# A change to a kernel

A Trainium2 kernel in raw Bass. Each change is traced through the code before it is run; then its result is given, and at the end why.

## The inputs

The reference program's inputs, by name, type and shape:

~~~text
x: float32 [6250, 256]
src: int32 [206250]
dst: int32 [206250]
edge_weight1: float32 [206250, 1]
L0_gnn_Wq: float32 [256, 256]
L0_gnn_bq: float32 [256]
L0_gnn_Wk: float32 [256, 256]
L0_gnn_bk: float32 [256]
L0_gnn_Wv: float32 [256, 256]
L0_gnn_bv: float32 [256]
L0_gnn_Wo: float32 [256, 256]
L0_gnn_bo: float32 [256]
L0_mix_w_qkv: float32 [1536, 256]
L0_mix_w_out: float32 [256, 512]
L0_mix_b_out: float32 [256]
L0_ffn_gate_w: float32 [256, 8]
L0_ffn_gate_b: float32 [8]
L0_ffn_w1: float32 [8, 256, 1024]
L0_ffn_b1: float32 [8, 1024]
L0_ffn_w2: float32 [8, 1024, 256]
L0_ffn_b2: float32 [8, 256]
~~~

## The kernel

This version passes the check below. Parts that the changes do not touch are left out, as marked.

~~~python
import concourse.bass as bass
from concourse import mybir
from contextlib import ExitStack
N = 6250
NT = 49
NP = NT * 128
E = 206250
NB = 1612
NBP = 1664
EP = NBP * 128
D = 256
H = 8
# ... lines 13 to 23 left out
BATCHES = ((0, 1), (1, 2), (2, 4), (4, 6), (6, 7))
AHEAD = 35
MIX = 16
FIRST_Q = 13
Q_TURNS = 6
AUX = 8
# ... lines 30 to 37 stand in the diff
class Sem:
    def __init__(self, handle):
        self.h = handle
        self.n = 0
    def inc(self, ins, k=1):
        ins.then_inc(self.h, k)
        self.n += k
        return (self, self.n)
class Waits:
    def __init__(self):
        self.seen = {}
    def __call__(self, eng, *tokens):
        for tok in tokens:
            if tok is None:
# ... lines 52 to 54 left out
            if self.seen.get(key, 0) < v:
                eng.wait_ge(s.h, v)
                self.seen[key] = v
def gps_layer_kernel(nc, x, src, dst, wall, ball, wmix, wqm, wout, wo, bo, b_out, gate_w, gate_b, w1, b1, w2, b2, out):
# ... lines 59 to 67 left out
    V, S, T, G, Y = nc.vector, nc.scalar, nc.tensor, nc.gpsimd, nc.sync
    ctx = ExitStack()
    with ctx:
        sems = {}
        def sem(name):
            sems[name] = Sem(ctx.enter_context(nc.semaphore(name)))
            return sems[name]
        A = ctx.enter_context(nc.sbuf_tensor("arena", [128, 53008 - WIDE], f32))
        with nc.sbuf_tensor("lead0", [128, 11776], f32) as _, nc.sbuf_tensor("row_halves", [128, 1024], f32r) as HX, \
                nc.sbuf_tensor("lead1", [128, 3200], f32) as _, nc.sbuf_tensor("front_halves", [128, 4352], f32r) as HF, \
                nc.sbuf_tensor("lead2", [128, 9792], f32) as _, nc.sbuf_tensor("rear_halves", [128, 2496], f32r) as HB:
            pass
        with nc.sbuf_tensor("halves", [128, WIDE], f32r) as HL:
# ... lines 81 to 83 left out
        def take(n):
            top[0] += n
            assert top[0] <= 53008 - WIDE, top[0]
            return A[:, top[0] - n:top[0]]
        def r3(ap, b):
            return ap.rearrange("p (a b) -> p a b", b=b)
        def dram(name, shape, dt=f32):
            return nc.dram_tensor(name, shape, dt, kind="Internal").ap()
        ps = [ctx.enter_context(nc.psum_tensor(f"ps{i}", [128, 512], f32)) for i in range(8)]
        kv_d = dram("kv_d", [NP, ROW])
        q_d = dram("q_d", [NP, QI])
        dst_d = dram("dst_d", [NBP, 128], i32)
        src_d = dram("src_d", [NBP, 128], i32)
# ... lines 97 to 100 left out
        sv, sa, sp, sg = sem("sv"), sem("sa"), sem("sp"), sem("sg")
        wait = Waits()
        def v(ins):
            return sv.inc(ins)
        def a(ins):
            return sa.inc(ins)
        def g(ins):
            return sg.inc(ins)
        def dma(eng, o, i, s, **kw):
            return s.inc(eng.dma_start(o, i, **kw), 16)
        def product(o, pairs, first=True, last=True):
            for i, (l, r) in enumerate(pairs):
# ... lines 113 to 115 left out
        R1 = R12[:, 0:50 * QI]
        R2 = R12[:, 50 * QI:WIDE]
        R3 = take(3848 + TW * (CH + 2) // 2)
        IDX = R12[:, WIDE - 3200:WIDE]
        xnT = R0.rearrange("p (t k n) -> p t k n", k=2, n=128)
# ... lines 121 to 123 left out
        iota = take(128)
# ... lines 125 to 131 left out
        nodeid = take(50)
# ... lines 133 to 141 left out
        ixb = [take(J).bitcast(i32) for _ in range(RING)]
        alpha = [take(8) for _ in range(RING)]
        permc = take(1).bitcast(i32)
        S_sb = take(8 * (J + 2))
        means = [take(256) for _ in range(2)]
# ... lines 147 to 151 left out
        rin = take(8)
        pre = [512]
        def temp(n):
            pre[0] += n
            assert pre[0] <= 2048
            return R3[:, pre[0] - n:pre[0]]
# ... lines 158 to 164 stand in the diff
        S.preload_act_table_set("natural_log_exp_and_others")
        t_c = g(G.memset(ident, 0.0))
        t_c1 = g(G.memset(tri, 1.0))
        t_c2 = g(G.memset(ones, 1.0))
        wait(G, t_c2)
        t_id = g(G.affine_select(out=ident, in_=ident, compare_op=ALU.not_equal, fill=1.0, base=0,
                                 pattern=[[-1, 128]], channel_multiplier=1))
        t_tri = g(G.affine_select(out=tri, in_=tri, compare_op=ALU.is_gt, fill=0.0, base=0,
                                  pattern=[[1, 128]], channel_multiplier=-1))
        io_i = sml[0].bitcast(i32)
        t_io = g(G.iota(R3[:, 0:128].bitcast(i32), pattern=[[1, 128]], base=0, channel_multiplier=0))
        t_nd = g(G.iota(io_i[:, 0:50], pattern=[[1, 50]], base=0, channel_multiplier=NT))
        g(G.iota(tokid, pattern=[[128, 50]], base=0, channel_multiplier=1))
        t_pp = g(G.iota(io_i[:, 50:51], pattern=[[0, 1]], base=0, channel_multiplier=1))
        wait(V, t_pp, t_tri, t_id)
        v(V.tensor_copy(iota, R3[:, 0:128].bitcast(i32)))
        v(V.tensor_copy(nodeid, io_i[:, 0:50]))
        t_tn = v(V.tensor_copy(trib, tri))
        v(V.tensor_copy(onesb, ones))
        v(V.memset(epsc, EPS))
        t_k = v(V.tensor_copy(e0, io_i[:, 50:51]))
        wait(V, t_k)
        v(V.tensor_scalar(out=valid, in0=e0, scalar1=float(N - 48 * 128), scalar2=None, op0=ALU.is_lt))
        v(V.tensor_scalar(out=e1, in0=e0, scalar1=1.0, scalar2=None, op0=ALU.is_equal))
# ... lines 189 to 194 stand in the diff
        def load_x(grp, q=Y):
            b = grp % 3
            if grp < 6:
                r = x[grp * 896:(grp + 1) * 896, :].rearrange("(t p) d -> p t d", p=128)
                return dma(q, xbuf[b], r, s_x[b])
            r = x[grp * 896:grp * 896 + 768, :].rearrange("(t p) d -> p t d", p=128)
            dma(q, xbuf[b][:, 0:6, :], r, s_x[b])
            return dma(q, xbuf[b][0:N - 48 * 128, 6, :], x[48 * 128:N, :], s_x[b])
        t_x = {0: load_x(0, S)}
        s_w = sem("s_w")
# ... lines 205 to 209 left out
        dma(S, W, kpart(wall), s_w)
        t_w = dma(S, bal, row(ball).to_broadcast([128, 768]), s_w)
        t_x[1] = load_x(1, S)
        s_pad, s_ed, s_fi = sem("s_pad"), sem("s_ed"), sem("s_fi")
# ... lines 214 to 218 left out
        wait(G, g(G.memset(blank, 0.0)))
        t_em = g(G.memset(r3(blank, HR)[:, :, 256].bitcast(i32), 1 << 20))
        flat = lambda d: d.rearrange("a b -> (a b)")
        npad = EP - E
        dma(Y, flat(dst_d)[0:E].rearrange("(a b) -> a b", b=825), dst.rearrange("(a b) -> a b", b=825), s_ed)
        wait(Y, t_b)
        dma(Y, flat(dst_d)[E:E + 86].rearrange("(a b) -> a b", a=1), bigi[0:1, 0:86], s_ed)
        t_ed = dma(Y, dst_d[NB:NBP, :], bigi[0:NBP - NB, :], s_ed)
        assert E + 86 == NB * 128
        firsts = temp(13)
        fi_i = temp(13).bitcast(i32)
        wait(Y, t_ed)
        t_fi = dma(Y, fi_i, dst_d.rearrange("(a p) j -> p a j", p=128)[:, :, 0], s_fi, allow_slow_non_contiguous=True)
        t_x[2] = load_x(2)
        s_w2 = sem("s_w2")
        dma(Y, wmx, kpart(wmix), s_w2)
        dma(Y, wo_s, kpart(wo), s_w2)
        dma(Y, gw, kpart(gate_w), s_w2)
        dma(Y, gbias, row(gate_b).to_broadcast([128, 8]), s_w2)
        t_w2 = (s_w2, s_w2.n)
        s_pz = sem("s_pz")
        dma(Y, flat(src_d)[0:E].rearrange("(a b) -> a b", b=825), src.rearrange("(a b) -> a b", b=825), s_pz)
        wait(Y, t_z)
        dma(Y, flat(src_d)[E:E + 86].rearrange("(a b) -> a b", a=1), zero[0:1, 0:86].bitcast(i32), s_pz)
        t_src = dma(Y, src_d[NB:NBP, :], zero[0:NBP - NB, 0:128].bitcast(i32), s_pz)
        st = take(42)
        mv = take(14)
        rs, nmr = take(7), temp(7)
# ... lines 247 to 252 left out
        def inverse_root(o, i, eps=None):
            wait(S, a(S.activation(o, i, ACT.Ln, bias=epsc if eps is None else eps)))
            return a(S.activation(o, o, ACT.Exp, scale=-0.5))
        def root(n):
            wait(S, (sv, sv.n))
            return inverse_root(rs[:, 0:n], r3(mv, 2)[:, 0:n, 1])
        def center(xt, i, o=None):
            wait(V, (sv, sv.n))
            o = xt if o is None else o
            return v(V.tensor_scalar(out=o[:, i, :], in0=xt[:, i, :], scalar1=mv[:, 2 * i:2 * i + 1],
                                     scalar2=rs[:, i:i + 1], op0=ALU.subtract, op1=ALU.mult))
# ... lines 264 to 270 left out
        t_n = {(0, 6): norm(xbuf[0], 7)}
# ... lines 272 to 276 left out
        cnt, below = temp(50), temp(1)
# ... lines 278 to 288 left out
        t = v(V.tensor_tensor(hi, hi, over, ALU.subtract))
        wait(V, t)
        t = v(V.scalar_tensor_tensor(out=lo, in0=hi, scalar=-float(NT), in1=firsts, op0=ALU.mult, op1=ALU.add))
        v(V.tensor_tensor(oneH, iota.unsqueeze(1).to_broadcast([128, NB13, 128]), hi.unsqueeze(2).to_broadcast([128, NB13, 128]), ALU.is_equal))
        wait(V, t)
        t = v(V.tensor_tensor(oneL, iota[:, 0:NT].unsqueeze(1).to_broadcast([128, NB13, NT]),
                              lo.unsqueeze(2).to_broadcast([128, NB13, NT]), ALU.is_equal))
# ... lines 296 to 298 left out
        t_hist = sp.inc(m)
        t = v(V.memset(cnt[:, 0:1], 0.0))
        wait(V, t_hist)
        t = v(V.tensor_copy(cnt[:, 1:50], ps[5][:, 0:NT]))
        wait(V, t)
        t = v(V.tensor_tensor_scan(R1[:, 1280:1330], cnt, cnt, 0.0, ALU.add, ALU.bypass))
        wait(T, t, t_tri)
        t_below = sp.inc(T.matmul(ps[5][:, 64:65], tri, R1[:, 1329:1330], start=True, stop=True))
# ... lines 307 to 309 left out
        t_cnt = v(V.tensor_scalar(out=cnt, in0=R1[:, 1280:1330], scalar1=below, scalar2=None, op0=ALU.add))
        blk = temp(50)
        blki = temp(50).bitcast(i32)
        rows = R1[:, 2 * NBP:2 * NBP + 6400].bitcast(i32).rearrange("p (t j) -> p t j", j=128)
        less = r3(R1[:, 0:3200].bitcast(bf16), 128)
        fine, rp, deg = temp(50), temp(50), temp(50)
        OHf = R1[:, 0:3136].bitcast(bf16)
        OHc = r3(OHf, 128)
        of_rank = r3(R1[:, 9600:10112], 128)
        rankf = temp(50)
        low = r3(R1[:, 3840:10112], 128)
        high = r3(R1[:, 10660:10660 + 13 * NT], NT)
        spreadv = [R1[:, o:o + 1911].rearrange("p (t c n) -> p t c n", c=3, n=NT) for o in (0, 1920)]
# ... lines 323 to 329 stand in the diff
        def pump(n=1):
# ... lines 331 to 382 stand in the diff
            v(V.tensor_copy(vals[:, :, 2], deg[:, 0:NT]))
            wait(V, (sv, sv.n))
            t = v(V.tensor_scalar(out=fine[:, 0:NT], in0=deg[:, 0:NT], scalar1=-1.0, scalar2=127.0, op0=ALU.mult, op1=ALU.add))
            wait(V, t)
            t = v(V.tensor_scalar(out=fine[:, 0:NT], in0=fine[:, 0:NT], scalar1=0.0, scalar2=None, op0=ALU.max))
# ... lines 388 to 394 stand in the diff
            for c in range(NT):
                m = T.matmul(ps[5][:, c:c + 1], OHc[:, c, :], onesb[:, 0:1], start=True, stop=True)
                if c == NT // 2:
                    sp.inc(m)
                    yield
            t_size = sp.inc(m)
            yield
            yield
# ... lines 403 to 407 left out
            v(V.tensor_tensor(part_f[:, 0:NT], start_[:, 0:NT], part_f[:, 0:NT], ALU.subtract))
            wait(T, t)
            t_base = sp.inc(T.matmul(ps[7][:, 0:1], tri, start_[:, NT - 1:NT], start=True, stop=True))
            yield
            yield
# ... lines 413 to 417 left out
            yield
            made, read = {}, {}
            for q in range(14):
                if q < 13:
                    b = ps[5 + 2 * (q % 2)]
                    wait(T, read.get(q - 2))
                    for i in range(min(4, NT - 4 * q)):
                        c = 4 * q + i
                        T.matmul(b[:, i * 128:(i + 1) * 128], start_[:, c:c + 1].to_broadcast([128, 128]), ident, start=True, stop=False)
                        m = T.matmul(b[:, i * 128:(i + 1) * 128], trib, OHc[:, c, :], start=False, stop=True)
                    made[q] = sp.inc(m)
                if q >= 1:
                    u = q - 1
                    wait(V, made[u], t)
                    for c in range(4 * u, min(4 * u + 4, NT)):
                        i = c - 4 * u
                        t = read[u] = v(V.scalar_tensor_tensor(out=of_rank[:, i, :], in0=ps[5 + 2 * (u % 2)][:, i * 128:(i + 1) * 128], scalar=1.0,
                                                               in1=OHc[:, c, :], op0=ALU.mult, op1=ALU.mult, accum_out=rankf[:, c:c + 1]))
                yield
            wait(V, t)
            v(V.tensor_copy(rank[:, 0:NT], rankf[:, 0:NT]))
            wait(V, (sv, sv.n))
            v(V.tensor_scalar(out=part_i[:, 0:NT], in0=rank[:, 0:NT], scalar1=7, scalar2=None, op0=ALU.arith_shift_right))
            wait(V, (sv, sv.n))
            v(V.tensor_copy(part_f[:, 0:NT], part_i[:, 0:NT]))
            wait(V, (sv, sv.n))
            t = v(V.scalar_tensor_tensor(out=rest[:, 0:NT], in0=part_f[:, 0:NT], scalar=-128.0, in1=rankf[:, 0:NT], op0=ALU.mult, op1=ALU.add))
# ... lines 445 to 451 stand in the diff
            def spread_values(q):
                c0, c1 = QUARTERS[q]
# ... lines 454 to 460 stand in the diff
                                                 vals[:, c0:c1, :].unsqueeze(3).to_broadcast([128, n, 3, NT]), ALU.mult))
                yield
            def place(q):
                c0, c1 = QUARTERS[q]
                c1 = min(c1, NT)
                wait(T, spread_to[q])
                for c in range(c0, c1):
                    m = T.matmul(sorted_[:, 0:3 * NT], low[:, c, :], spreadv[q % 2][:, c - c0, :, :].rearrange("p c n -> p (c n)"),
                                 start=(c == 0), stop=(c == NT - 1))
                    if c - c0 == (c1 - c0) // 2:
                        sp.inc(m)
                        yield
                found[q] = sp.inc(m)
            spread_to = {}
            for q in range(5):
                if q < 4:
                    yield from spread_values(q)
                if q > 0:
                    yield from place(q - 1)
                    yield
            yield
            yield
            yield from tables(found[3], r3(sorted_[:, 0:3 * NT], NT))
# ... lines 484 to 490 stand in the diff
        ind = temp(CH)
        nth = R3[:, 32:32 + CH]
        nrow, last_, few = R3[0:1, 2560:2560 + CH], R3[0:1, 2976:2976 + CH + 4], R3[0:1, 3400:3400 + NT]
        spot = R3[0:1, 2048:2048 + CH]
        tabC = R3[0:1, 3848:3848 + TW * (CH + 2) // 2].bitcast(i16).rearrange("p (c w) -> p c w", w=TW)
        tabF = R3[0:1, 3848:3848 + TW * (CH + 2) // 2].bitcast(u16)
        t_rg = [None]
        def tables(t_tb, digit):
# ... lines 499 to 507 left out
            while not t_kv:
                yield
            assert t_own_
            wait(V, t_hz, *t_own_, *t_kv)
            t_q49 = v(V.memset(qi[:, NT, :], 0.0))
            wait(G, t_q49, t_ds, *t_own_, *t_kv)
            for c in range(FIRST_Q):
                (s_q0 if c < RING else s_q).inc(G.indirect_dma_start(out=qi[:, c, :], out_offset=None, in_=q_d,
                                                                     in_offset=bass.IndirectOffsetOnAxis(ap=permS[:, c:c + 1], axis=0)), 16)
            yield
            wait(T, t_ds)
            t = sp.inc(T.transpose(ps[5][0:50, 0:128], degS, ident))
            yield
            yield
# ... lines 522 to 539 left out
            t = sp.inc(T.matmul(ps[5][0:50, 192:193], tri[0:50, 0:50], mxd[0:50, 5:6], start=True, stop=True))
            t_i = v(V.tensor_copy(nth[:, 0:128], iota))
            for i in range(1, 3):
                n_ = min(128, CH - 128 * i)
                t_i = v(V.tensor_scalar(out=nth[:, 128 * i:128 * i + n_], in0=iota[:, 0:n_], scalar1=128.0 * i, scalar2=None, op0=ALU.add))
            t_z_ = v(V.memset(nsl, 0))
            yield
            yield
# ... lines 548 to 552 left out
            v(V.scalar_tensor_tensor(out=cf[:, 0:1], in0=pf, scalar=-8.0, in1=mxd[0:50, 6:7], op0=ALU.mult, op1=ALU.subtract))
# ... lines 554 to 561 left out
            t = v(V.scalar_tensor_tensor(out=ind[0:50, :], in0=nth[0:50, :], scalar=pe, in1=ind[0:50, :], op0=ALU.is_ge, op1=ALU.subtract))
            wait(T, t)
            made_ = []
            for i in range(3):
                made_.append(sp.inc(T.matmul(ps[5 + i][0:1, 0:CH], cf[:, i:i + 1], ind[0:50, :], start=True, stop=True)))
# ... lines 567 to 570 left out
            yield
            yield
# ... lines 573 to 575 left out
            made_.append(sp.inc(T.matmul(ps[5][0:1, 0:CH], cf[:, 3:4], ind[0:50, :], start=True, stop=True)))
# ... lines 577 to 583 left out
            yield
            wait(V, t, made_[2])
            v(V.tensor_scalar(out=tabC[:, 1:CH + 1, 1], in0=spot, scalar1=float(MB) / BLK, scalar2=None, op0=ALU.mult))
            v(V.tensor_scalar(out=tabC[:, 0:CH - 1, 3], in0=ps[7][0:1, 1:CH], scalar1=float(QI // BLK), scalar2=None, op0=ALU.mult))
            t = v(V.tensor_scalar(out=spot, in0=spot, scalar1=256.0, scalar2=None, op0=ALU.add))
            wait(V, t, made_[3])
            v(V.scalar_tensor_tensor(out=tabC[:, 0:CH - RING, 4], in0=ps[7][0:1, RING:CH], scalar=float(QI // BLK - 1),
                                     in1=spot[:, RING:CH], op0=ALU.mult, op1=ALU.add))
            t_f6 = v(V.scalar_tensor_tensor(out=mtmp[0:1, 58:58 + RING], in0=ps[7][0:1, 0:RING], scalar=float(QI // BLK - 1),
# ... lines 593 to 596 left out
            yield
# ... lines 598 to 604 left out
            yield
# ... lines 606 to 614 left out
            yield
            wait(V, t_hz)
            v(V.memset(maskT[:, :, :, J], 0.0))
            t_nch = v(V.tensor_tensor(maskT[:, :, :, 0:J],
                                      r3(iota[:, 0:BLK], J).unsqueeze(1).to_broadcast([128, NT + 1, BLK // J, J]),
                                      degS.unsqueeze(2).unsqueeze(3).to_broadcast([128, NT + 1, BLK // J, J]), ALU.is_ge))
# ... lines 621 to 625 left out
        v(V.tensor_scalar(out=W[:, :, 512:768], in0=W[:, :, 512:768], scalar1=32.0 ** -0.5, scalar2=None, op0=ALU.mult))
        t_bl = v(V.tensor_scalar(out=bal[:, 512:768], in0=bal[:, 512:768], scalar1=32.0 ** -0.5, scalar2=None, op0=ALU.mult))
        wh, wl = r3(HB[:, 0:1536], 768), r3(HF[:, 0:1536], 768)
        wait(S, t_bl)
        t_wh = a(S.activation(wh, W, ACT.Copy))
        wait(V, t_wh, t_bl)
        t_W = v(V.tensor_tensor(wl, W, wh.bitcast(f32), ALU.subtract))
# ... lines 633 to 637 left out
        s_st = [sem(f"s_st{i}") for i in range(3)]
        xq = [r3(HX[:, 512 * i:512 + 512 * i], 256) for i in range(2)]
        t_lo, t_mm = {}, {}
        t_st = [None] * 3
        t_ev = {}
        t_xT = {}
# ... lines 644 to 652 left out
        def center_s(xt, i, t_nm):
            wait(S, t_nm)
            return a(S.activation(xt[:, i, :], xt[:, i, :], ACT.Identity, bias=nmr[:, i:i + 1], scale=rs[:, i:i + 1]))
        s_xn = sem("s_xn")
        t_nm = {}
        s_hz = sem("s_hz")
        empty = blank
        for grp in range(7):
            for j in range(7):
                t = grp * 7 + j
                if grp > 0 and j + 2 < 7:
                    t_n[grp, j + 2] = center_s(xbuf[grp % 3], j + 2, t_nm[grp])
                if grp + 1 < 7 and j in (2, 3, 4):
                    wait(V, t_x[grp + 1])
                    spread(xbuf[(grp + 1) % 3], range(0, 2) if j == 2 else range(2, 4) if j == 3 else range(4, 7))
                if grp + 1 < 7 and j == 5:
                    wait(V, t_n[grp, 6])
                    t_sq_ = root(7)
                if grp + 1 < 7 and j == 6:
                    wait(V, t_sq_)
# ... lines 673 to 689 stand in the diff
                    tiles = [t - 1]
                else:
                    tiles = []
                if t == NT - 1:
                    tiles.append(t)
                for u in tiles:
                    b0, b1_ = ps[2 * (u % 2)], ps[2 * (u % 2) + 1]
                    wait(T, t_lo[u], t_bias.get(u - 2), t_W)
                    for b_, c0, n in ((b0, 0, 512), (b1_, 512, 256)):
# ... lines 699 to 705 stand in the diff
                    t_bias[u] = v(V.tensor_tensor(stage[u % 3][:, 520:776], b1_[:, 0:256], bal[:, 512:768], ALU.add))
                    wait(Y, t_bias[u])
                    dma(Y, kv_d[u * 128:(u + 1) * 128, :], stage[u % 3][:, 0:ROW], s_st[u % 3])
                    t_st[u % 3] = dma(Y, q_d[u * 128:(u + 1) * 128, 0:256], stage[u % 3][:, ROW:ROW + 256], s_st[u % 3])
                    if 16 <= u < 32:
                        i = u - 16
                        wait(Y, t_em)
# ... lines 713 to 718 stand in the diff
            if grp + 3 < 7:
                if grp + 3 == 6:
                    wait(V, t_tp[grp * 7 + 6])
                    wait(Y, v(V.memset(xbuf[0][:, 6, :], 0.0)))
                wait(Y, t_tp[grp * 7 + 6])
# ... lines 724 to 731 stand in the diff
        wait(V, (s_xn, s_xn.n), t_wm)
        V.memset(st[:, 16:17], 64 * EPS)
        t_wm = v(V.tensor_tensor(W0.rearrange("p k (g d) -> p (k g) d", d=64), wmx.rearrange("p k (g d) -> p (k g) d", d=64),
                                 mean.unsqueeze(2).to_broadcast([128, 32, 64]), ALU.subtract))
        e_fr = sem("e_fr").h
        def grant(n, *tokens):
            wait(T, *tokens)
            for _ in range(n):
# ... lines 740 to 745 left out
        slow, kvs, q_row, o_row = prod[:, 0:256], prod[:, 256:256 + ROW], prod[:, 776:776 + QI], prod[:, 1096:1352]
# ... lines 747 to 754 left out
        xw_ = [r3(b, 128) for b in (R0[:, 10368:10624], R0[:, 10624:10880], R1[:, NT * QI:NT * QI + 256])]
# ... lines 756 to 773 left out
        def esem(n):
            return sem("e_" + n).h
# ... lines 776 to 787 left out
        assert FIRST_Q + RING * Q_TURNS == NT
        s_ag = sem("s_ag")
# ... lines 790 to 792 left out
        s_x2 = [sem(f"s_x2_{i}") for i in range(7)]
        s_we = [sem("s_we0"), sem("s_we1")]
# ... lines 795 to 800 left out
        def attention_in(grp):
            t_x2[grp] = dma(Y, XH[:, tiles_of(grp), 0:256], at_d[grp * 896:grp * 896 + 896, :].rearrange("(t p) d -> p t d", p=128), s_x2[grp])
        def base_in(grp):
            n_, r0, c0 = (7 if grp < 6 else 6), grp * 896 + 128, place(7 * grp)
            t_x2[grp] = dma(Y, XH[:, c0:c0 + n_, 256:512], base_d[r0:r0 + 128 * n_, :].rearrange("(t p) d -> p t d", p=128), s_x2[grp])
            if grp == 6:
                t_x2[grp] = dma(Y, XH[:, place(48), 256:512], base_d[0:128, :], s_x2[grp])
        loop = ExitStack()
        block = loop.enter_context(nc.Block())
        def regs(e, pre, names, init):
            out_ = []
            for n, i in zip(names, init):
                r = e.alloc_register(pre + n)
                e.reg_mov(r, i)
                out_.append(r)
# ... lines 816 to 819 left out
        def aligned(e, kind, end, hint=False):
            return nc.Fori(0, end, engines=(kind,))
        def rounds(e, pre, body, step, between, aux=AUX, kind=None, early=None):
            def turns(end, hint=False):
                return aligned(e, kind, end, hint) if kind is not None else e.Fori(0, end)
            (cnt_,) = regs(e, pre, ["cnt"], [1])
            e.reg_load(cnt_, nsl[0:1, 62:63])
            e.reg_add(cnt_, cnt_, -(MIX + 2 + AUX))
            if early is not None:
# ... lines 829 to 834 left out
            with turns(MIX if early is None else MIX - 1 - Q_TURNS, True):
# ... lines 836 to 847 left out
        def late_tiles(e, ns, tl, tile):
            e.reg_mov(tl, 0)
            e.reg_load(ns, nsl[0:1, 0:1])
            with e.While(lambda: val(e, ns) > 0):
# ... lines 852 to 854 left out
                e.reg_load(ns, nsl[0:1, bass.ds(val(e, tl, NT), 1)])
# ... lines 856 to 860 left out
        def _(e):
            p, u, bs, last = regs(e, "y_", ["p", "u", "bs", "last"], [0, 0, 0, 0])
            def tile_in(k):
                e.dma_start(xm[k], xn_d[bass.ds(val(e, u, 47 * 128), 128), :]).then_inc(e_x[k], 16)
                e.dma_start(xr[k], x[bass.ds(val(e, u, 47 * 128), 128), :]).then_inc(e_x[k], 16)
                e.reg_add(u, u, 128)
            e.wait_ge(sv.h, t_rg[0][1])
            e.wait_ge(s_q0.h, s_q0.n)
            for k in range(RING):
                e.reg_load(p, nsl[0:1, 52 + k:53 + k])
                e.dma_start(ixb[k], ixf[:, bass.ds(val(e, p, NT * QI + 320 - J), J)]).then_inc(e_i0, 16)
# ... lines 872 to 878 left out
            def mix_in(i):
                e.dma_start(xw_[i], xn_d[bass.ds(val(e, w, 47 * 128), 128), :].rearrange("p (k n) -> p k n", n=128)).then_inc(e_xw[i], 16)
# ... lines 881 to 913 left out
            s_we[0].inc(e.dma_start(w1r, kpart(w1[0])), 16)
# ... lines 915 to 920 left out
        def _(e):
# ... lines 922 to 926 left out
            def body(k):
# ... lines 928 to 934 left out
                def fetch(j):
                    e.indirect_dma_start(out=kvb[k][:, j, :], out_offset=None, in_=kv_d,
                                         in_offset=bass.IndirectOffsetOnAxis(ap=ixb[k][:, j:j + 1], axis=0)).then_inc(e_arr[k], 16)
# ... lines 938 to 972 left out
            for c in range(FIRST_Q, NT):
                k = (c - FIRST_Q) % RING
                body(k)
                e.indirect_dma_start(out=qi[:, c, :], out_offset=None, in_=q_d,
                                     in_offset=bass.IndirectOffsetOnAxis(ap=permS[:, c:c + 1], axis=0)).then_inc(e_qt[k], 16)
# ... lines 978 to 980 left out
            for c in range(NT):
                e.wait_ge(e_ao, c + 2)
                e.indirect_dma_start(out=at_d, out_offset=bass.IndirectOffsetOnAxis(ap=permS[:, c:c + 1], axis=0),
                                     in_=qs[:, c, :], in_offset=None).then_inc(s_ag.h, 16)
            late_tiles(e, ns, tl, late_tile)
        @block.scalar
        def _(e):
# ... lines 988 to 995 left out
            e.wait_ge(s_q.h, s_q.n)
            e.wait_ge(s_q0.h, s_q0.n)
            e.activation(q_ps, qsf[:, 0:256], ACT.Copy).then_inc(e_q, 1)
            e.wait_ge(e_n0, 1)
            def tile_end():
                with e.If_eq(f_, 1):
                    e.reg_add(tp, tp, 1)
                    e.wait_ge(e_tp, tp)
                    e.activation(aT, r3(ps[6][:, 0:256], 128), ACT.Copy).then_inc(e_at, 1)
                    e.wait_ge(e_wo, tp)
                    e.activation(qsf[:, bass.ds(val(e, o_at, NT * QI), 256)], ps[6][:, 256:512], ACT.Copy).then_inc(e_ao, 1)
                    e.reg_add(o_at, o_at, QI)
            def base_out(k):
# ... lines 1009 to 1011 left out
                e.activation(xm[k], base_ps[k % 2], ACT.Copy).then_inc(e_bc, 1)
                e.wait_ge(e_bc, bd)
                e.dma_start(base_d[bass.ds(val(e, u, 48 * 128), 128), :], xm[k]).then_inc(e_bs[k], 16)
                e.reg_add(u, u, 128)
            def take_raw():
                e.wait_ge(e_ks, g_)
                e.wait_ge(e_kv, g_)
                e.activation(raw, ps[4][:, :], ACT.Copy).then_inc(e_ke, 1)
# ... lines 1020 to 1032 left out
            def join(i):
                if i < 2:
                    take_raw()
                if i == 3:
                    e.wait_ge(e_kv, UNITS + 1)
                    e.activation(dsb, finite, ACT.Copy, scale=0.0).then_inc(e_kz, 1)
# ... lines 1039 to 1044 left out
                if i == 5:
# ... lines 1046 to 1048 left out
                    e.activation(T1[:, 512:1024], ps[7][:, :], ACT.Copy).then_inc(e_ke, 1)
                if i == 7:
                    e.wait_ge(e_kv, UNITS + 3)
                    e.activation(M_flat, ps[4][:, :], ACT.Copy, scale=64.0 / N).then_inc(e_ke, 1)
# ... lines 1053 to 1058 left out
            def indices(k):
                e.activation(ixb[k], ixf[:, bass.ds(val(e, ix_, NT * QI + 320 - J), J)], ACT.Copy).then_inc(e_ix, 1)
# ... lines 1061 to 1098 left out
            def late_tile():
# ... lines 1100 to 1102 left out
                e.activation(aT, r3(ps[6][:, 0:256], 128), ACT.Copy).then_inc(l_at, 1)
                e.wait_ge(l_wo, ld)
                e.activation(o_row, ps[6][:, 256:512], ACT.Copy).then_inc(l_ao, 1)
            late_tiles(e, ns, tl, late_tile)
        @block.tensor
        def _(e):
# ... lines 1109 to 1229 left out
        def _(e):
# ... lines 1231 to 1234 left out
            e.wait_ge(s_q.h, s_q.n)
            e.wait_ge(s_q0.h, s_q0.n)
# ... lines 1237 to 1253 left out
            def divide(out_, done):
# ... lines 1255 to 1258 left out
                e.tensor_tensor(out_.rearrange("p (h d) -> p h d", d=32), acc3[:, :, 0:32],
                                rin.unsqueeze(2).to_broadcast([128, 8, 32]), ALU.mult).then_inc(done, 1)
            def scores(k, count, arrived):
                e.wait_ge(e_arr[k], arrived)
                e.tensor_tensor(prod.rearrange("p (j n) -> p j n", n=256), kvb[k][:, :, 0:256],
                                q_ps.unsqueeze(1).to_broadcast([128, J, 256]), ALU.mult).then_inc(e_prod, 1)
# ... lines 1265 to 1279 left out
            def fade(k):
                e.wait_ge(e_sc, cg)
                e.tensor_tensor(acc3, acc3, alpha[(k + 3) % RING].unsqueeze(2).to_broadcast([128, 8, 33]), ALU.mult).then_inc(e_al, 1)
            def body(k):
# ... lines 1284 to 1290 left out
                e.tensor_tensor(kvv[b], kvv[b], p3.unsqueeze(3).to_broadcast([128, J, 8, 33]), ALU.mult).then_inc(e_pv, 1)
# ... lines 1292 to 1297 left out
                e.tensor_tensor(D3, S3[:, 0:J + 1, :], peak.unsqueeze(1).to_broadcast([128, J + 1, 8]), ALU.subtract).then_inc(e_d, 1)
# ... lines 1299 to 1366 left out
        for grp in range(2, 7):
# ... lines 1368 to 1381 left out
        v(V.tensor_scalar(out=rev, in0=iota[:, 0:8], scalar1=-1.0, scalar2=8.0, op0=ALU.mult, op1=ALU.add))
# ... lines 1383 to 1387 left out
        v(V.tensor_scalar(out=void, in0=valid, scalar1=-16384.0, scalar2=16384.0, op0=ALU.mult, op1=ALU.add))
# ... lines 1389 to 1393 left out
        s_o, s_sc = sem("s_o"), sem("s_sc")
# ... lines 1395 to 1397 left out
        def turn_h(u):
            pt = ps[4 + u % 3]
            wait(T, t_h[u], t_hT.get(u - 3))
# ... lines 1401 to 1403 left out
            wait(S, t_, t_lg.get(u - 3))
            t_hT[u] = a(S.activation(hT[u % 3], r3(pt[:, 0:256], 128), ACT.Copy))
        def gate(u):
            wait(T, t_hT[u], t_ld.get(u // 7 - 2))
# ... lines 1408 to 1414 left out
        def route(g0, g1):
            c0, c1 = 7 * g0, 7 * g1
# ... lines 1417 to 1428 left out
            wait(S, t)
# ... lines 1430 to 1443 left out
            tm = sp.inc(T.matmul(b[:, 0:8 * n], tri, oh[:, :, 1:n + 1], start=False, stop=True))
# ... lines 1445 to 1451 left out
            wait(V, tm)
# ... lines 1453 to 1460 left out
            wait(G, t_sl, t_hz)
# ... lines 1462 to 1473 left out
        def spread2(grp):
            s2, mv2 = st2[grp % 2], mvs[grp % 2]
            wait(V, t_x2[grp], t_h.get(grp * 7 - 8))
# ... lines 1477 to 1485 left out
        def root2(grp, t_):
            wait(S, t_)
# ... lines 1488 to 1516 left out
        def load_w(e, i):
            wait(Y, t_ws[i].get(e - 1))
            t_wl[i][e] = dma(Y, (w1r, w2r)[i], kpart((w1, w2)[i][e]), s_we[i])
        def split(eng, inc, hi, lo, x):
            wait(eng, inc(eng.tensor_copy(hi, x)))
            return inc(eng.tensor_tensor(lo, x, hi.bitcast(f32), ALU.subtract))
        def split_w(e, i):
            w, hi, lo = [z[:, o:o + 2048] for z, o in ((R0, 2048 * i), (HL, (25344, 20480)[i]), (HL, (27392, 22528)[i]))]
            wait(G, t_wl[i][e], (t_l1, t_l2)[i].get(e - 1))
            for c in range(0, 2048, 256):
                t = g(G.tensor_copy(hi[:, c:c + 256], w[:, c:c + 256]))
            wait(G, t)
# ... lines 1529 to 1531 left out
        wait(G, t_fin)
        split_w(0, 0)
        t_nm = {0: scale2(0, root2(0, spread2(0)))}
        for s_ in range(NT + 3):
            grp, i = divmod(s_, 7)
            if i == 0 and grp < 7:
# ... lines 1538 to 1540 left out
                wait(S, t_nm[grp])
# ... lines 1542 to 1561 left out
        s_re = [sem("s_re0"), sem("s_re1")]
        s_rf = [sem("s_rf0"), sem("s_rf1")]
        s_ye = [sem(f"s_ye{i}") for i in range(4)]
        s_b = sem("s_b")
        dma(Y, b1_s, b1, s_b)
        t_bb = dma(Y, b2_s, b2.rearrange("(a e) d -> a (e d)", a=1).to_broadcast([128, 2048]), s_b)
        def load_r(e):
            wait(Y, t_sc, t_o, t_xp.get(e - 2), *t_y.get(e - 2, ()))
# ... lines 1570 to 1576 left out
        def turn(e, jj):
            wait(T, t_rl[e][jj])
            for k in range(2):
                b = ps[k]
                wait(T, bank_free.get(k))
# ... lines 1582 to 1584 left out
                wait(V, t_xp[e], t_l1.get(e - 1))
# ... lines 1586 to 1596 left out
        wait(S, t_bb, t_sc, t_o)
        wait(V, t_bb)
        wait(G, t_o, t_sc)
        for e in range(8):
# ... lines 1601 to 1607 left out
            for f in range(8):
                for n, (c0, cw) in enumerate(COLS):
                    i = 2 + (f * 2 + n) % 4
                    wait(T, bank_free.get(i))
# ... lines 1612 to 1614 left out
                    wait(S, t, t_l2.get(e - 1), t_hs.get(e * 8 + f - 2))
# ... lines 1616 to 1624 left out
            for j in range(0, 8, 2):
# ... lines 1626 to 1629 left out
                wait(T, bank_free.get(i))
# ... lines 1631 to 1640 left out
                wait(V, t_l2[e], t_yq.get(q - 4))
                bank_free[i] = v(V.tensor_tensor(r3(y, 256), r3(ps[i][:, :], 256),
                                                 b2_s[:, e * 256:(e + 1) * 256].unsqueeze(1).to_broadcast([128, 2, 256]), ALU.add))
                wait(S, bank_free[i])
# ... lines 1645 to 1654 left out
                wait(G, t)
# ... lines 1656 to 1663 left out
def kernel(x, src, dst, edge_weight1, L0_gnn_Wq, L0_gnn_bq, L0_gnn_Wk, L0_gnn_bk, L0_gnn_Wv, L0_gnn_bv, L0_gnn_Wo,
# ... lines 1665 to 1682 left out
    for name, arr in arrays.items():
        arr = np.ascontiguousarray(arr)
        feed["in_" + name] = arr
        args.append(nc.dram_tensor("in_" + name, arr.shape, mybir.dt.from_np(arr.dtype), kind="ExternalInput").ap())
# ... lines 1687 to 1690 left out
~~~

## The check

Each version is built for the chip and then run in the instruction-level simulator with its race detector on. The run must end, and the outputs must be finite and agree with the reference within bounds. A version can fail by a data race, a semaphore race, a deadlock, NaN or inf, wrong values, a read of memory that it has not written, or a refusal by the build. The simulator fills memory that was never written with NaN and refuses most reads of bytes that still belong to an earlier tile.

## Change 1, to the kernel above

~~~diff
--- before.py
+++ after.py
@@ -30,8 +30,9 @@
 CH = 300
 QI = 320
 WIDE = 50 * QI + 4 * J * ROW
-WAIT_ROWS = 21
-PER_TILE = 3
+WAIT_ROWS = 23
+ROWS_AT = (6, 5, 4, 4)
+OWN_AT = 40
 PUMP = 2
 EPS = 1e-5
 BIG = 1e30
@@ -158,7 +159,7 @@
         trib = temp(64).bitcast(bf16)
         e1 = temp(1)
         onesb = temp(64).bitcast(bf16)
-        vals = r3(temp(NT * 3), 3)
+        iota_ps, node_ps, vals = ps[4][:, 0:128], ps[4][:, 128:178], r3(ps[4][:, 192:192 + NT * 3], 3)
         rank = temp(50).bitcast(i32)
         start_ = temp(50)
         sml = [temp(64) for _ in range(3)]
@@ -189,6 +190,8 @@
         v(V.tensor_copy(pidx, e0))
         v(V.tensor_scalar(out=big49, in0=e0, scalar1=float(NT), scalar2=1000.0, op0=ALU.is_equal, op1=ALU.mult))
         wait(V, (sv, sv.n))
+        v(V.tensor_copy(iota_ps, iota))
+        v(V.tensor_copy(node_ps, nodeid))
         t_const = v(V.tensor_scalar(out=e0, in0=e0, scalar1=0.0, scalar2=None, op0=ALU.is_equal))
         xbuf = [r3(R2[:, o:o + 1792], 256) for o in (12352, 6400, 8192)]
         s_x = [sem(f"s_x{i}") for i in range(3)]
@@ -323,7 +326,7 @@
         part_i = R1[:, 10496:10546].bitcast(i32)
         part_f = R1[:, 10546:10596]
         rest = R1[:, 10596:10646]
-        s_row = sem("s_row")
+        s_row = [sem(f"s_row{i}") for i in range(4)]
         QUARTERS = [(0, 13), (13, 26), (26, 39), (39, 50)]
         more = [None]
         t_kv = []
@@ -331,52 +334,42 @@
             for _ in range(n):
                 if more[0] is not None and next(more[0], "end") == "end":
                     more[0] = None
-        def take_rows(t_blk):
-            wait(G, t_blk, t_ed)
-            for c in range(50):
-                s_row.inc(G.indirect_dma_start(out=rows[:, c, :], out_offset=None, in_=dst_d,
-                                               in_offset=bass.IndirectOffsetOnAxis(ap=blki[:, c:c + 1], axis=0)), 16)
-                if c % PER_TILE == PER_TILE - 1:
-                    yield
+        wait(V, t_cnt)
+        t = v(V.tensor_scalar(out=blk, in0=cnt, scalar1=-1.0, scalar2=0.0, op0=ALU.add, op1=ALU.max))
+        wait(V, t)
+        t_blk = v(V.tensor_copy(blki, blk))
+        wait(G, t_blk, t_ed)
+        for i, (c0, c1) in enumerate(QUARTERS):
+            for c in range(c0, c1):
+                s_row[i].inc(G.indirect_dma_start(out=rows[:, c, :], out_offset=None, in_=dst_d,
+                                                  in_offset=bass.IndirectOffsetOnAxis(ap=blki[:, c:c + 1], axis=0)), 16)
         def take_own(t_rp):
             wait(G, t_rp, t_src)
             for c in range(NT):
-                t_own = s_ix.inc(G.indirect_dma_start(out=own[c // 32][:, c % 32, :], out_offset=None, in_=src_d,
-                                                      in_offset=bass.IndirectOffsetOnAxis(ap=rpc[:, c:c + 1], axis=1)), 16)
-                if c % PER_TILE == PER_TILE - 1:
+                s_ix[c // 32].inc(G.indirect_dma_start(out=own[c // 32][:, c % 32, :], out_offset=None, in_=src_d,
+                                                       in_offset=bass.IndirectOffsetOnAxis(ap=rpc[:, c:c + 1], axis=1)), 16)
+        def store_own():
+            ids_of = q_d.rearrange("(p c) d -> p c d", c=NT)
+            wait(Y, (s_ix[0], s_ix[0].n))
+            dma(Y, ids_of[:, 0:32, 256:QI], own[0].bitcast(f32), s_own)
+            wait(Y, (s_ix[1], s_ix[1].n))
+            t_own_.append(dma(Y, ids_of[:, 32:NT, 256:QI], own[1].bitcast(f32), s_own))
+        def ranks():
+            for i, (c0, c1) in enumerate(QUARTERS):
+                for _ in range(ROWS_AT[i]):
                     yield
-            wait(Y, t_own)
-            ids_of = q_d.rearrange("(p c) d -> p c d", c=NT)
-            dma(Y, ids_of[:, 0:32, 256:QI], own[0].bitcast(f32), s_own)
-            t_own_.append(dma(Y, ids_of[:, 32:NT, 256:QI], own[1].bitcast(f32), s_own))
-        fetching = [None]
-        def fetch_some(*behind):
-            if fetching[0] is not None:
-                wait(G, *behind)
-                if next(fetching[0], "end") == "end":
-                    fetching[0] = None
-        def ranks():
-            wait(V, t_cnt)
-            t = v(V.tensor_scalar(out=blk, in0=cnt, scalar1=-1.0, scalar2=0.0, op0=ALU.add, op1=ALU.max))
-            wait(V, t)
-            fetching[0] = take_rows(v(V.tensor_copy(blki, blk)))
-            for _ in range(WAIT_ROWS):
-                yield
-            assert fetching[0] is None
-            wait(V, (s_row, s_row.n))
-            for c0, c1 in QUARTERS:
+                wait(V, (s_row[i], s_row[i].n))
                 t = v(V.tensor_tensor(less[:, c0:c1, :], rows[:, c0:c1, :],
-                                      nodeid[:, c0:c1].unsqueeze(2).to_broadcast([128, c1 - c0, 128]), ALU.is_lt))
+                                      node_ps[:, c0:c1].unsqueeze(2).to_broadcast([128, c1 - c0, 128]), ALU.is_lt))
                 yield
                 wait(V, t)
                 t = v(V.tensor_reduce(fine[:, c0:c1], less[:, c0:c1, :], AX.X, ALU.add))
-                yield
             wait(V, t)
             t = v(V.scalar_tensor_tensor(out=rp, in0=blk, scalar=128.0, in1=fine, op0=ALU.mult, op1=ALU.add))
             wait(V, t)
             v(V.tensor_tensor(deg[:, 0:NT], rp[:, 1:50], rp[:, 0:NT], ALU.subtract))
             t = v(V.tensor_copy(rpc[:, 0:NT], rp[:, 0:NT]))
-            fetching[0] = take_own(t)
+            take_own(t)
             wait(V, t)
             v(V.tensor_copy(vals[:, :, 0], nodeid[:, 0:NT]))
             v(V.tensor_copy(vals[:, :, 1], rp[:, 0:NT]))
@@ -388,7 +381,7 @@
             wait(V, t)
             for c0, c1 in QUARTERS:
                 c1 = min(c1, NT)
-                t = v(V.tensor_tensor(OHc[:, c0:c1, :], iota.unsqueeze(1).to_broadcast([128, c1 - c0, 128]),
+                t = v(V.tensor_tensor(OHc[:, c0:c1, :], iota_ps.unsqueeze(1).to_broadcast([128, c1 - c0, 128]),
                                       fine[:, c0:c1].unsqueeze(2).to_broadcast([128, c1 - c0, 128]), ALU.is_equal))
                 yield
             wait(T, t, t_tn)
@@ -445,7 +438,7 @@
             wait(V, t)
             for c0, c1 in QUARTERS:
                 c1 = min(c1, NT)
-                t = v(V.tensor_tensor(low[:, c0:c1, :], iota.unsqueeze(1).to_broadcast([128, c1 - c0, 128]),
+                t = v(V.tensor_tensor(low[:, c0:c1, :], iota_ps.unsqueeze(1).to_broadcast([128, c1 - c0, 128]),
                                       rest[:, c0:c1].unsqueeze(2).to_broadcast([128, c1 - c0, 128]), ALU.is_equal))
                 yield
             found, sorted_ = {}, ps[7]
@@ -454,7 +447,7 @@
                 c1 = min(c1, NT)
                 n = c1 - c0
                 wait(V, (sv, sv.n))
-                t = v(V.tensor_tensor(high[:, 0:n, :], iota[:, 0:NT].unsqueeze(1).to_broadcast([128, n, NT]),
+                t = v(V.tensor_tensor(high[:, 0:n, :], iota_ps[:, 0:NT].unsqueeze(1).to_broadcast([128, n, NT]),
                                       part_f[:, c0:c1].unsqueeze(2).to_broadcast([128, n, NT]), ALU.is_equal))
                 wait(V, t, found.get(q - 2))
                 spread_to[q] = v(V.tensor_tensor(spreadv[q % 2][:, 0:n, :, :], high[:, 0:n, :].unsqueeze(2).to_broadcast([128, n, 3, NT]),
@@ -484,7 +477,8 @@
         qi = r3(R1, QI)
         qs = qi[:, :, 0:256]
         own = [r3(R2[:, 4352:6400], BLK).bitcast(i32), r3(R3[:, 2048:2048 + (NT - 32) * BLK], BLK).bitcast(i32)]
-        s_ix, s_own, s_q, s_q0 = sem("s_ix"), sem("s_own"), sem("s_q"), sem("s_q0")
+        s_ix = [sem("s_ix0"), sem("s_ix1")]
+        s_own, s_q, s_q0 = sem("s_own"), sem("s_q"), sem("s_q0")
         t_own_ = []
         maskT = R3[:, 2048:2048 + (NT + 1) * MB // 2].bitcast(bf16).rearrange("p (t c j) -> p t c j", c=BLK // J, j=J + 1)
         rpc = temp(50).bitcast(i32)
@@ -673,17 +667,17 @@
                     t_nm[grp + 1] = v(V.scalar_tensor_tensor(out=nmr, in0=r3(mv, 2)[:, :, 0], scalar=-1.0, in1=rs, op0=ALU.mult, op1=ALU.mult))
                     for i in range(2):
                         t_n[grp + 1, i] = center_s(xbuf[(grp + 1) % 3], i, t_nm[grp + 1])
-                pt = ps[6]
-                wait(T, t_n[grp, j] if grp else t_n[0, 6], t_xT.get(t - 1), t_id)
+                pt = ps[6][:, 256 * (t % 2):256 * (t % 2) + 256]
+                wait(T, t_n[grp, j] if grp else t_n[0, 6], t_lo.get(t - 2), t_id)
                 for k in range(2):
                     t_tp[t] = sp.inc(T.transpose(pt[:, k * 128:(k + 1) * 128], xbuf[grp % 3][:, j, k * 128:(k + 1) * 128], ident))
                 wait(S, t_tp[t])
-                t_xT[t] = a(S.activation(xnT[:, t, :, :], r3(pt[:, 0:256], 128), ACT.Copy))
+                t_xT[t] = a(S.activation(xnT[:, t, :, :], r3(pt, 128), ACT.Copy))
                 hi_, lo_ = [xq[t % 2][:, i, :].rearrange("p (k n) -> p k n", k=2) for i in range(2)]
                 wait(S, t_xT[t], t_mm.get(t - 2))
                 t_ = a(S.activation(hi_, xnT[:, t, :, :], ACT.Copy))
                 wait(V, t_)
-                t_lo[t] = v(V.tensor_tensor(lo_, xnT[:, t, :, :], hi_.bitcast(f32), ALU.subtract))
+                t_lo[t] = v(V.tensor_tensor(lo_, r3(pt, 128), hi_.bitcast(f32), ALU.subtract))
                 if t > WAIT_ROWS:
                     pump()
                 if t > 0:
@@ -699,7 +693,6 @@
                         m = product(b_[:, 0:n], [(xq[u % 2][:, i, k * 128:(k + 1) * 128], w[:, k, c0:c0 + n]) for k in range(2)
                                                  for i, w in ((0, wh), (0, wl), (1, wh))])
                     t_mm[u] = tm = sp.inc(m)
-                    fetch_some(tm)
                     wait(V, tm, t_st[u % 3])
                     v(V.tensor_tensor(stage[u % 3][:, 0:256], b0[:, 0:256], bal[:, 0:256], ALU.add))
                     v(V.tensor_tensor(stv[u % 3][:, :, 0:32], r3(b0[:, 256:512], 32), r3(bal[:, 256:512], 32), ALU.add))
@@ -713,6 +706,8 @@
                         t_hz = dma(Y, hb_d[i * 512:(i + 1) * 512, :].rearrange("(p j) d -> p (j d)", p=128), empty, s_hz)
                     if u == 0:
                         more[0] = ranks()
+                    if u == OWN_AT:
+                        store_own()
                     if u == 42:
                         t_wm = mix_mean()
                     pump()
@@ -724,8 +719,6 @@
                 t_x[grp + 3] = load_x(grp + 3)
             wait(Y, t_xT[grp * 7 + 6])
             dma(Y, xn_d[grp * 896:(grp + 1) * 896, :].rearrange("(t p) d -> p t d", p=128), r3(R0[:, grp * 1792:(grp + 1) * 1792], 256), s_xn)
-        while fetching[0] is not None:
-            fetch_some()
         t_kv += t_st
         while more[0] is not None:
             pump()
~~~

### Trace

1. The diff, in order.
- Constants: WAIT_ROWS 21 to 23, PER_TILE gone, ROWS_AT and OWN_AT = 40 new.
- `vals` leaves R3; `iota_ps`, `node_ps` and `vals` become columns 0:128, 128:178 and 192:339 of ps[4].
- Two VectorE copies fill `iota_ps` and `node_ps`.
- `s_row` becomes four semaphores.
- All 50 row gathers are issued before the tile loop. `take_own` issues 49 gathers at once, and `store_own` is split off. `ranks` waits per quarter. `fetch_some` is gone.
- Three comparisons read `iota_ps`.
- `s_ix` becomes two semaphores.
- `pt` becomes half of ps[6], chosen by t % 2. The TensorE wait goes from `t_xT.get(t - 1)` to `t_lo.get(t - 2)`. `lo_` reads `pt` instead of `xnT`.
- `store_own()` is called at u == 40, and the drain loop is removed.

2. ps[4] layout: 49*3 = 147, so 192+147 = 339, below 512 fp32. VectorE writes 4-byte values there, which the Trainium skill's PSUM page allows. `nodeid` and `iota` were written before `wait(V, (sv, sv.n))`, and the copies follow that wait. Later VectorE readers come after waits on higher `sv` values, for example `wait(V, t_cnt)`. `vals` is written in `ranks`, and `spread_values` waits on `(sv, sv.n)` before reading it. Each comparison has one PSUM input (`iota_ps` or `node_ps`) and one SBUF input. The multiply takes `high` from SBUF and `vals` from PSUM. No operand rule is broken. In the printed loop the projections use banks 0 to 3, the transposes bank 6, and `ranks` banks 5 and 7. The body of `mix_mean` is left out.

3. Row gathers. Do the waits count correctly? The quarters hold 13, 13, 13 and 11 gathers, so the totals are 208, 208, 208 and 176. Each wait asks for its semaphore's full total, so no partial sum of overlapping DMAs can meet it. `blki` is covered by `t_blk` and `dst_d` by `t_ed`. The destination is R1[3328:9728]. The histogram reads are finished by `t_hist`, ahead of `t_cnt`, and `R1[:, 1280:1330]` lies below the region. The old code also held the gathers behind `tm` of tile 1, and hence behind `t_W`. The placement of `W` is left out, so no fault can be stated there.

4. Pumps. The quarter yields are 6+1+5+1+4+1+4+1 = 23. Pump 1 occurs at t = 1 (u = 0), pump 23 at t = 23. At t = 24, `t > WAIT_ROWS` adds a pump, which is the 24th and reaches `take_own`. That is well before u = 40, so `store_own` sees `s_ix[0].n` = 32*16 = 512 and `s_ix[1].n` = 17*16 = 272. Both are full totals. `t_own_` is filled at u = 40, before `t_kv` gets entries after the loop, so `assert t_own_` holds. The GpSimd queue no longer waits on `tm`, but `take_own` waits for `t_rp` and `t_src`, which cover the index and source. own[1] is R3[2048:3136], above the temps that end by 2048. own[0] is R2[4352:6400], between the front halves and xbuf at 6400.

5. Less and reduce. The yield after the reduction is gone. The next quarter writes disjoint columns of `less`, and the final `wait(V, t)` covers all earlier `sv` counts. `low` later overwrites `rows`, after the four comparisons have read them. This closes.

6. The ps[6] change, by bytes. t = 0 writes columns 0:256, t = 1 writes 256:512, and t = 2 writes 0:256 again after `t_lo[0]`. `t_lo[0]` waits on `t_`, which follows `t_xT[0]`, so both readers of that half are done. Each half is safe as plain memory.

7. The same change, by bank. Both halves are the same 2 KiB bank and the same four quadrants. Can TensorE write one half while another engine reads the other? At t = 2 TensorE has waited for `t_n[0, 6]`, `t_lo[0]` and `t_id`. The previous TensorE work was the transposes of t = 1 and the matmuls of u = 0, which waited for `t_lo[0]`, `t_bias.get(-2)` and `t_W`. Neither `t_xT[1]` nor `t_lo[1]` appears. ScalarE's copy of `pt` for t = 1 waits only on `t_tp[1]`, and VectorE's `lo_` for t = 1 waits on the ScalarE `hi_`. So the transposes of t = 2 into columns 0:256 are unordered with the ScalarE read and VectorE read of columns 256:512.

8. A middle trip, t = 24 (grp 3, j 3). TensorE waits for `t_n[3, 3]`, a ScalarE operation issued at t = 22, and for `t_lo[22]`. The ScalarE instruction for `t_xT[23]` is issued later than that `center_s`, so the token does not cover it. VectorE reaches `t_lo[23]` only after the three bias adds of u = 21 and that iteration's pump. TensorE meanwhile needs only the twelve products of u = 22. A pump can carry a comparison of 13*128 = 1664 elements, so VectorE can be late while TensorE is already at the transposes.

9. The last trip, t = 48. TensorE waits on `t_lo[46]` and `t_n[6, 6]`. `t_xT[47]` and `t_lo[47]` are still unordered with its transposes. Could `t_bias.get(u - 2)` close it? At iteration 47, u = 46 asks for `t_bias[44]`, issued on VectorE before `t_lo[47]`, so it does not.

10. A second pair: VectorE's `t_lo[t]` reads one half while ScalarE's `t_xT[t+1]` reads the other, waiting only on `t_tp[t+1]`. The skill's PSUM page says that any two different engines on one bank and quadrant collide, even at disjoint columns and even for two reads, and that the guard must be by bank. The removed token `t_xT.get(t - 1)` had closed TensorE against ScalarE, and the old `lo_` read SBUF.

11. Weighing. Counts, operands and the deferred stores close on printed lines. The two ps[6] halves leave TensorE against VectorE and ScalarE unordered within one bank from the second tile onward, on almost every trip. The expected failure is a PSUM bank conflict reported as a data race, before any values are compared. Some doubt remains over whether the detector reports disjoint columns of one bank.

Verdict before the run: it fails with a data race (chance of passing: 27 in 100).

### Result

The version failed with a data race.

~~~text
PsumBankConflict: PSUM bank conflict (core 0): Activation READ(ps6) and the earlier PE WRITE(ps6) both use PSUM bank 6, partitions 0-31, and nothing orders them: the earlier instruction is PE instruction #18 and engine Activation is only synchronized with PE instructions through #16.
Prior Instruction I-357 :  PE Matmult out=[dt.float32@ps6_set+384:[[512, 128], [1, 128]]] in=[dt.float32@arena_set+17147:[[20368, 128], [1, 128]], dt.float32@wide_set+28736:[[32640, 128], [1, 128]]] start_tensor_calc=True stop_tensor_calc=True is_transpose=True tile_size=(128, 128) tile_position=(0, 0)  update:S[sp]++1
Current Instruction I-351 : ACT Activation wait:S[sp]>=4 out=[dt.float32@arena_set:[[20368, 128], [1, 256]]] in=[dt.float32@ps6_set:[[512, 128], [1, 256]], 0, 1, 0] func=ActivationFunctionType.Copy  update:S[sa]++1
~~~

## Trying a fix

Step 7 found this fault. PE #18 writes ps6+384 for t = 1; Activation I-351 reads `ps6` for t = 0, synchronized only through #16. The repair must order each transpose after both previous readers; `t_lo[t - 1]` covers both and closes step 10. No other printed bank repeats it.

~~~diff
--- before.py
+++ after.py
@@ -669,5 +669,5 @@
                         t_n[grp + 1, i] = center_s(xbuf[(grp + 1) % 3], i, t_nm[grp + 1])
                 pt = ps[6][:, 256 * (t % 2):256 * (t % 2) + 256]
-                wait(T, t_n[grp, j] if grp else t_n[0, 6], t_lo.get(t - 2), t_id)
+                wait(T, t_n[grp, j] if grp else t_n[0, 6], t_lo.get(t - 1), t_id)
                 for k in range(2):
                     t_tp[t] = sp.inc(T.transpose(pt[:, k * 128:(k + 1) * 128], xbuf[grp % 3][:, j, k * 128:(k + 1) * 128], ident))
~~~

VectorE's `t_lo[t - 1]` follows `t_`, which follows `t_xT[t - 1]`, so TensorE writes bank 6 only after both reads. ScalarE's next read then follows VectorE's through `t_tp`. The token is already issued, so no deadlock arises, and no count changes. The remaining risk lies in code this stop never reached: the early gathers' overlap with left-out buffers, and `mix_mean` possibly using ps[4]. That keeps the chance moderate rather than high. Chance of passing: 77 in 100.

The patched version passed the check.

The passing run confirms that waiting for `t_lo[t - 1]` orders bank 6 for the detector; the patched version was not run on a chip. The patch cures the fault, since both readers must finish before the next transposes. It gives up the overlap of those transposes with the reads. The halves chosen by `256 * (t % 2)` no longer serve a purpose, but `lo_` still reads `pt`.

## Why change 1 failed

The deciding rule is in the Trainium skill's PSUM page: two different engines must be ordered by bank × quadrant, not by address. Before the change, `t_xT.get(t - 1)` held the transposes behind ScalarE's read, and `lo_` read `xnT` in SBUF.

That page measured TensorE writes against ScalarE reads at disjoint columns raising `PSUM_COLLISION`, with wrong data for the reader, so a chip could raise that error and read wrong values if the accesses overlap in time. This kernel on a chip: not run.

The trace in hindsight. The forecast before the failing run was right. Step 7 decided it, by setting the missing `t_xT` token against the shared bank. It worked on t = 2 against the t = 1 reads; the message shows the same fault one trip earlier.

The second pair in step 10, VectorE against ScalarE, is not named by the message. In the patched version it is ordered through TensorE: `t_xT[t + 1]` waits for `t_tp[t + 1]`, whose transposes wait for `t_lo[t]`. The doubt in step 11 is settled: the detector does report disjoint columns of one bank.

To carry over. When a PSUM buffer is split into alternating halves and the reuse wait is relaxed to match, check whether both halves lie in one 2 KiB bank. If they do, every pair of different engines whose accesses to the two halves share a 32-partition quadrant still needs an ordering, reads against reads included.
